# A change to a kernel

A Trainium2 kernel in raw Bass. Each change is traced through the code before it is run; then its result is given, and at the end why.

## The inputs

From the reference program:

~~~python
kernel_name = 'mk_decoder_preln_d4_seqx_r8_60c2d7'
~~~

The reference program's inputs, by name, type and shape:

~~~text
x: float32 [8, 256, 128]
ctx_1024: float32 [8, 64, 128]
mask_SxS2_bk1: bool [256, 64]
mask_BxS2_bk0: bool [8, 64]
mask_BxS2_bf1: bool [8, 64]
L0_attn_wq: float32 [128, 128]
L0_attn_wk: float32 [128, 128]
L0_attn_wv: float32 [128, 128]
L0_attn_wo: float32 [128, 128]
L0_attn_pope_bias: float32 [16, 8]
L0_xattn_W_q: float32 [128, 128]
L0_xattn_b_q: float32 [128]
L0_xattn_W_k: float32 [128, 128]
L0_xattn_b_k: float32 [128]
L0_xattn_W_v: float32 [128, 128]
L0_xattn_b_v: float32 [128]
L0_ffn_ln_g: float32 [128]
L0_ffn_ln_b: float32 [128]
L0_ffn_router_w: float32 [128, 8]
L0_ffn_up_W: float32 [8, 128, 512]
L0_ffn_up_b: float32 [8, 512]
L0_ffn_down_W: float32 [8, 512, 128]
L0_ffn_down_b: float32 [8, 128]
L0_ffn_spec0_W: float32 [2, 512, 512]
L0_ffn_spec0_b: float32 [2, 512]
L0_ffn_ln0_g: float32 [2, 512]
L0_ffn_ln0_b: float32 [2, 512]
L0_ffn_spec1a_W: float32 [2, 512, 256]
L0_ffn_spec1a_b: float32 [2, 256]
L0_ffn_spec1b_W: float32 [2, 256, 512]
L0_ffn_spec1b_b: float32 [2, 512]
L0_ffn_ln1_g: float32 [2, 512]
L0_ffn_ln1_b: float32 [2, 512]
L0_ffn_spec2_W: float32 [2, 512, 512]
L0_ffn_spec2_b: float32 [2, 512]
L1_attn_A_log: float32 [128, 16]
L1_attn_B_p: float32 [128, 16]
L1_attn_C_p: float32 [128, 16]
L1_attn_D_p: float32 [128]
L1_attn_W_dt: float32 [128, 128]
L1_attn_b_dt: float32 [128]
L1_xattn_q_w: float32 [128, 128]
L1_xattn_q_b: float32 [128]
L1_xattn_kv_w: float32 [256, 128]
L1_xattn_kv_b: float32 [256]
L1_xattn_proj_w: float32 [128, 128]
L1_xattn_proj_b: float32 [128]
L1_ffn_w_gate: float32 [512, 128]
L1_ffn_w_up: float32 [512, 128]
L1_ffn_w_down: float32 [128, 512]
L2_attn_Wq: float32 [1024, 128]
L2_attn_Wk: float32 [256, 128]
L2_attn_Wv: float32 [256, 128]
L2_attn_Wo: float32 [128, 1024]
L2_attn_Wkc: float32 [16, 64]
L2_attn_Wg_slc: float32 [16, 128]
L2_attn_Wg_swa: float32 [16, 128]
L2_xattn_Wq: float32 [128, 128]
L2_xattn_bq: float32 [128]
L2_xattn_Wk: float32 [128, 128]
L2_xattn_bk: float32 [128]
L2_xattn_Wv: float32 [128, 128]
L2_xattn_bv: float32 [128]
L2_xattn_Wo: float32 [128, 128]
L2_xattn_bo: float32 [128]
L2_xattn_w1: float32 [64, 3]
L2_xattn_b1: float32 [64]
L2_xattn_w2: float32 [64, 64]
L2_xattn_b2: float32 [64]
L2_xattn_w3: float32 [1, 64]
L2_xattn_b3: float32 [1]
L2_ffn_Wg: float32 [128, 1]
L2_ffn_Wq: float32 [128, 128]
L2_ffn_Wk: float32 [128, 128]
L2_ffn_Wv: float32 [128, 128]
L2_ffn_Wo: float32 [128, 128]
L3_attn_wq: float32 [128, 128]
L3_attn_wk: float32 [128, 32]
L3_attn_wv: float32 [128, 32]
L3_attn_wo: float32 [128, 128]
L3_xattn_g1: float32 [128]
L3_xattn_b1: float32 [128]
L3_xattn_g2: float32 [128]
L3_xattn_b2: float32 [128]
L3_xattn_Wq: float32 [128, 1024]
L3_xattn_Wkv: float32 [128, 2048]
L3_xattn_Wo: float32 [1024, 128]
L3_xattn_bo: float32 [128]
L3_ffn_Wr: float32 [128, 8]
L3_ffn_W1: float32 [8, 128, 512]
L3_ffn_W2: float32 [8, 512, 128]
~~~

## The kernel

This version passes the check below. Parts that the changes do not touch are left out, as marked.

~~~python
from contextlib import ExitStack
from itertools import zip_longest
import numpy as np
import concourse.bass as bass
from concourse import mybir
F32 = mybir.dt.float32
BF16 = mybir.dt.bfloat16
U8 = mybir.dt.uint8
U32 = mybir.dt.uint32
I32 = mybir.dt.int32
ALU = mybir.AluOpType
ACT = mybir.ActivationFunctionType
AX = mybir.AxisListType
B, S, D, SC = 8, 256, 128, 64
QT = S // 128
NT = B * QT
H = 16
# ... lines 18 to 20 left out
class Weights:
    def __init__(self, nc, name, dram, at):
        self.nc, self.dram, self.at = nc, dram, at
        self.stack = ExitStack()
        self.sb = self.stack.enter_context(nc.sbuf_tensor(f"{name}_weights", [128, dram.shape[1]], F32))
        self.loaded = nc.alloc_semaphore(f"{name}_weights_loaded")
# ... lines 27 to 35 left out
class Stage:
    def __init__(self, nc, name):
        self.nc, self.name = nc, name
        self.stack = ExitStack()
        self.sems = []
    def sb(self, name, shape, dt=F32):
        return self.stack.enter_context(self.nc.sbuf_tensor(f"{self.name}_{name}", shape, dt))
    def ps(self, name, shape=(128, 512), dt=F32):
        return self.stack.enter_context(self.nc.psum_tensor(f"{self.name}_{name}", list(shape), dt))
    def sem(self, name):
        s = self.nc.alloc_semaphore(f"{self.name}_{name}")
        self.sems.append(s)
        return s
# ... lines 49 to 52 left out
class Ring:
    def __init__(self, st, name, banks, uses):
        self.banks = [st.ps(f"{name}{i}") for i in range(banks)]
        self.filled = [st.sem(f"{name}{i}_filled") for i in range(banks)]
        self.freed = [st.sem(f"{name}{i}_freed") for i in range(banks)]
        self.n = banks
        self.per = [(uses - i + banks - 1) // banks for i in range(banks)]
    def bank(self, k):
        return self.banks[k % self.n]
    def full(self, k):
        return self.filled[k % self.n]
    def free(self, k):
        return self.freed[k % self.n]
# ... lines 66 to 68 left out
    def wait_free(self, eng, b, k):
        eng.wait_ge(self.free(k), b * self.per[k % self.n] + k // self.n + 1)
    def wait_filled(self, eng, b, k):
        eng.wait_ge(self.full(k), b * self.per[k % self.n] + k // self.n + 1)
    def wait_emptied(self, eng, b, k):
        eng.wait_ge(self.free(k), b * self.per[k % self.n] + k // self.n + 2)
# ... lines 75 to 80 left out
class Lane:
    def __init__(self, st, lane=0, lanes=1, tag=None):
        tag = f"lane{lane}_" if tag is None else tag
        self.nc, self.lane, self.lanes = st.nc, lane, lanes
        self.sb = lambda name, *a: st.sb(tag + name, *a)
        self.ps = lambda name, *a: st.ps(tag + name, *a)
        self.sem = lambda name: st.sem(tag + name)
# ... lines 88 to 95 left out
class Norm:
    def __init__(self, st, x, of=None):
        self.x, self.nc, self.of = x, st.nc, of
        self.batch = st.batch if isinstance(st, Lane) else lambda i: i
        if of:
            st = Lane(st, tag="again_")
        self.stats = st.sb("stats", [128, QT, 6])
        self.mv = st.sb("mv", [128, QT, 2])
        self.veps = st.sb("veps", [128, QT])
        self.rstd = st.sb("rstd", [128, QT])
        self.neghalf = st.sb("neghalf", [128, QT])
        self.xn = st.sb("xn", [128, QT, D])
        self.mv_done = st.sem("mv_done")
        self.veps_done = st.sem("veps_done")
        self.rstd_done = st.sem("rstd_done")
        self.xn_done = st.sem("xn_done")
        self.half_set = st.sem("half_set")
# ... lines 113 to 117 left out
    def take_moments(self, eng, i):
# ... lines 119 to 123 left out
        for t in range(QT):
            eng.bn_aggr(self.mv[:, t, :], self.stats[:, t, :]).then_inc(self.mv_done, 1)
# ... lines 126 to 140 left out
class SelfLane:
    LAG, PR = 2, 3
    SR = 2
    def __init__(self, st, lane, lanes, g, w, ktab, spec):
        self.g, self.w, self.ktab, self.spec = g, w, ktab, spec
        self.d, self.NG, self.causal = spec["d"], spec["groups"], spec["causal"]
        self.nq, self.nk, self.kreps = spec["qchunks"], spec["kchunks"], spec["heads_of_kchunk"]
        self.gates, self.rope = spec["gates"], spec["rope"]
        self.NP = H // 2
        self.NI = self.NP * QT
# ... lines 151 to 155 left out
        self.CH = self.nq + self.nk
# ... lines 157 to 162 left out
        self.share = self.nk * self.kreps == H
        self.act_tile = 1 if self.causal else 0
        st = Lane(st, lane, lanes)
        self.batch = st.batch
        self.R = Ring(st, "r", self.SR, self.SCORES + self.NI)
        self.T = Ring(st, "t", 2, self.OUT + 1)
        self.nrm = Norm(st, g["x"])
        self.xnT = st.sb("xnT", [128, S])
        self.q_sb = st.sb("q", [128, self.nq, S])
        self.k_sb = st.sb("k", [128, self.nk, S])
        self.tmp = st.sb("tmp", [128, 2 if self.rope else self.CH, 2, S])
        self.kbd = st.sb("kbd", [128, self.nk * self.kreps, S])
        self.v_sb = st.sb("v", [128, QT, self.NG, 5 * self.MW] if self.dense else [128, QT, self.nv // self.d, self.MW])
        self.P = [st.sb(f"p{i}", [128, 2, S]) for i in range(self.PR)]
        self.PT = [st.sb(f"pt{i}", [128, 2, QT, S]) for i in range(self.NB)]
        self.OT = st.sb("ot", [128, 1 if self.dense else self.NG, S])
        self.nmax = st.sb("nmax", [128, self.PR, 2])
        self.sums = st.sb("sums", [128, self.PR, 2])
        self.rec = st.sb("rec", [128, self.PR, 2])
        self.weight = st.sb("weight", [128, self.PR, 2])
        self.gate = st.sb("gate", [128, QT, 2, H])
        self.gsum = st.sb("gsum", [128, QT, H])
        self.parts, self.joined = st.sem("parts"), st.sem("joined")
        self.soft_abs, self.soft_exp, self.soft_ln = st.sem("soft_abs"), st.sem("soft_exp"), st.sem("soft_ln")
        self.soft_sum = st.sem("soft_sum")
        self.kbd_pool, self.kbd_vector, self.v_set = st.sem("kbd_pool"), st.sem("kbd_vector"), st.sem("v_set")
        self.kbd_scalar = st.sem("kbd_scalar")
# ... lines 190 to 211 left out
    def pool_start(self, pool, b):
        yield
        for k in range(1, self.CH + 1):
            if self.rope:
# ... lines 216 to 222 stand in the diff
        if not self.rope:
            yield
            for c in range(self.nk):
                self.lone_keys(pool, b, c)
            yield
    def pool_items(self, pool, b, first, end):
        for s in range(first, end):
            i = s - 1
            if 0 <= i < self.NI:
# ... lines 232 to 235 left out
                pool.tensor_tensor(P[:, :, 0:n], P[:, :, 0:n],
                                   by[:, i % self.PR, :].unsqueeze(2).to_broadcast([128, 2, n]),
# ... lines 238 to 240 left out
            yield
    def lone_keys(self, pool, b, c):
# ... lines 243 to 249 stand in the diff
                               self.w("kmask")[:, j:j + 2].unsqueeze(2).to_broadcast([128, 2, S]),
                               ALU.mult).then_inc(self.kbd_pool, 1)
    def lone_keys_vector(self, v, b, c):
        kreps = self.kreps
        v.wait_ge(self.joined, b * self.CH + self.nq + c + 1)
        for j in range(kreps):
            h = c * kreps + j
            if h // 2 % 3 == 0:
                one = v.tensor_scalar(self.kbd[:, h, :], self.k_sb[:, c, :], self.w("kmask")[:, j:j + 1], None, ALU.mult)
                if h % 2:
                    one.then_inc(self.kbd_vector, 1)
    def lone_keys_scalar(self, act, b, c):
        kreps = self.kreps
# ... lines 263 to 269 stand in the diff
    def tensor_start(self, pe, b):
        R, w, g, nv, xnT = self.R, self.w, self.g, self.nv, self.xnT
# ... lines 272 to 305 left out
    def tensor_items(self, pe, b, first, end):
        R, T, g, w, NI, LAG = self.R, self.T, self.g, self.w, self.NI, self.LAG
        for i in range(first, end):
            if i == 0:
                pe.wait_ge(self.joined, b * self.CH + self.nq)
            if i < NI:
                u, qt = divmod(i, QT)
                n = self.keys_of(qt)
                kh = self.khead(2 * u)
                if self.share:
# ... lines 316 to 322 stand in the diff
                mm = pe.matmul(so, self.q_sb[:, u * self.nq // self.NP, qt * 128:qt * 128 + 128],
                               self.kbd[:, kh:kh + 2, 0:n], start=True, stop=not self.causal)
                if self.causal:
                    mm = pe.matmul(so[:, :, n - 128:n], g["identb"][:, :],
                                   g["tri"][:, :].unsqueeze(1).to_broadcast([128, 2, 128]),
                                   start=False, stop=True)
                mm.then_inc(R.full(k), 1)
# ... lines 330 to 355 left out
    def products(self, pe, b, gr):
        T, MW, k = self.T, self.MW, self.group_use(gr)
# ... lines 358 to 360 left out
        for u in range(gr * self.per_group, (gr + 1) * self.per_group):
            for hh in range(2):
                h = 2 * u + hh
                j = h % (128 // MW)
                row = MW * gr if self.dense else MW * j
# ... lines 366 to 373 left out
    def pt_copy(self, copy, eng, b, j):
        T = self.T
        u, qt = divmod(j, QT)
# ... lines 377 to 389 left out
    def soft_exponential(self, act, b, k):
        a = self.tmp[:, k - 1, 0, :]
        act.wait_ge(self.soft_abs, b * self.CH + k)
        act.activation(a, a, ACT.Exp, scale=-1.0).then_inc(self.soft_exp, 1)
    def scalar_start(self, act, b):
        R, CH = self.R, self.CH
        R.wait_filled(act, b, 0)
        act.activation(self.xnT[:, :], R.bank(0)[:, 0:S], ACT.Copy).then_inc(R.free(0), 1)
        yield
        for k in range(1, CH + 1):
            if not self.rope:
                R.wait_filled(act, b, k)
# ... lines 402 to 408 stand in the diff
                           .rearrange("p (t g h) -> p t g h", t=QT, g=2), ACT.Exp, scale=-1.0)\
                .then_inc(R.free(self.G_USE), 1)
        if self.rope and self.share:
            for c in range(self.nk):
                self.lone_keys_scalar(act, b, c)
        yield
        if not self.rope:
            self.soft_exponential(act, b, CH)
            yield
            act.wait_ge(self.soft_exp, b * CH + CH)
# ... lines 419 to 424 left out
    def scalar_items(self, act, b, first, end):
        R, T, NI, LAG = self.R, self.T, self.NI, self.LAG
# ... lines 427 to 446 left out
    def vector_start(self, v, b):
        R, CH, w = self.R, self.CH, self.w
        SCALE = self.d ** -0.5
        yield
        for k in range(1, CH + 1):
            R.wait_filled(v, b, k)
            if self.rope:
                part = self.tmp[:, (k - 1) % 2, :, :]
                scale = SCALE if k <= self.nq else 1.0
                if k > 2:
                    v.wait_ge(self.joined, b * CH + k - 2)
# ... lines 458 to 460 left out
                v.wait_ge(self.parts, b * CH + k)
                v.sem_inc(R.free(k), 1)
            else:
                v.wait_ge(self.soft_abs, b * CH + k)
# ... lines 465 to 509 left out
    def vector_items(self, v, b, first, end):
        R, T, NI, LAG, x = self.R, self.T, self.NI, self.LAG, self.g["x"]
        for i in range(first, end):
# ... lines 513 to 523 left out
            if 0 <= j < NI:
# ... lines 525 to 527 left out
                if self.gates:
                    u, qt = divmod(j, QT)
# ... lines 530 to 547 left out
    NI = H // 2 * QT
# ... lines 549 to 556 left out
def self_attention(nc, g, name, wts, spec):
    LANES = 2
    nk, rope = spec["kchunks"], spec["rope"]
    st = Stage(nc, name)
# ... lines 561 to 565 left out
    lanes = [SelfLane(st, n, LANES, g, w, ktab, spec) for n in range(LANES)]
    with nc.Block(f"{name}_block") as block:
# ... lines 568 to 584 left out
        def _(act):
            if not rope:
                act.wait_ge(tables, 1)
                act.activation(phase[:, 1, :], phase[:, 0, :], ACT.Sin).then_inc(tables, 1)
                act.activation(phase[:, 2, :], phase[:, 0, :], ACT.Sin, scale=0.5).then_inc(tables, 1)
            batches(act, [(ln.scalar_start, ln.scalar_items, ln.STEPS) for ln in lanes])
        @block.vector
        def _(v):
            v.wait_ge(loaded, 16)
            if not rope:
# ... lines 595 to 612 left out
                v.wait_ge(tables, 3 + nk)
# ... lines 614 to 620 left out
class CrossLane:
    HI = 8
# ... lines 623 to 631 stand in the diff
        self.T = Ring(st, "t", 2, 4 if self.stats else self.I0 + NI + 3)
        self.scores = [st.ps(f"s{i}") for i in range(self.SR)]
        self.nrm = Norm(st, g["x"])
        self.xnT = st.sb("xnT", [128, S])
        self.q_sb = st.sb("q", [128, S])
        self.kbd = st.sb("kbd", [128, H, SC])
        self.ctx2 = st.sb("ctx2", [128, 2, SC])
        self.vbd = st.sb("vbd", [128, 2 * (128 + 16)])
        self.P = st.sb("p", [128, NI, HI, SC])
        self.sq = st.sb("sq", [128, NI, HI, SC]) if self.stats else None
        self.PT = st.sb("pt", [128, H // 2, S])
        self.OT = st.sb("ot", [128, S])
        self.over = st.sb("over", [128, S])
        self.top = st.sb("top", [128, NI, HI])
# ... lines 646 to 651 stand in the diff
        self.s_filled, self.top_done, self.sub_done = st.sem("s_filled"), st.sem("top_done"), st.sem("sub_done")
        self.kmask_done = st.sem("kmask_done")
        self.exp_done, self.sum_done, self.rec_done = st.sem("exp_done"), st.sem("sum_done"), st.sem("rec_done")
        self.p_done, self.sq_done, self.rows_done = st.sem("p_done"), st.sem("sq_done"), st.sem("rows_done")
        self.added = st.sem("added")
    def sync_setup(self, sp):
        self.T.credit(sp)
        sp.sem_inc(self.sub_done, self.SR)
# ... lines 660 to 668 left out
    def pool(self, pool, b):
        HI, NI, P = self.HI, self.NI, self.P
        pool.wait_ge(self.kmask_done, b + 1)
        self.lone_keys(pool, b, 1).then_inc(self.kbd_pool, 1)
# ... lines 673 to 684 left out
    def tensor(self, pe, b):
        HI, NI, T, w, g = self.HI, self.NI, self.T, self.w, self.g
# ... lines 687 to 690 left out
        mm.then_inc(T.full(self.XT), 1)
        yield
# ... lines 693 to 702 stand in the diff
            if i == 0:
                T.wait_emptied(pe, b, self.Q)
            if i < NI:
                t, hh = divmod(i, 2)
                if i < 2:
                    pe.wait_ge(self.kbd_pool if i else self.kbd_vector, b + 1)
                pe.wait_ge(self.sub_done, b * NI + i + 1)
                bank = self.scores[i % self.SR]
                mm = pe.matmul(bank[:, :], self.q_sb[:, t * 128:t * 128 + 128],
                               self.kbd[:, hh * HI:hh * HI + HI, :], start=True, stop=(self.mode != "plain"))
                if self.mode == "plain":
                    mm = pe.matmul(bank[:, :].rearrange("p (h k) -> p h k", h=HI), g["onesb"][:, :],
# ... lines 715 to 720 stand in the diff
                T.wait_free(pe, b, self.I0 + i)
                for m in range(4):
                    mm = pe.transpose(T.bank(self.I0 + i)[:, m * 128:m * 128 + 128],
                                      self.P[:, i, 2 * m:2 * m + 2, :], g["ident"][:, :])
# ... lines 725 to 731 stand in the diff
            for f in range(3):
                for t in range(QT):
                    mm = pe.matmul(T.bank(k)[0:64, 0:H], self.w1s[:, f * 64:f * 64 + 64],
                                   self.row[:, f, 2 * t:2 * t + 2, :], start=(n == 0), stop=(n == 3 * QT - 1))
# ... lines 736 to 738 left out
        else:
            k = self.I0 + NI
            pe.wait_ge(self.v_half, 2 * b + 2)
            T.wait_emptied(pe, b, k - 2)
            T.wait_emptied(pe, b, k - 1)
            for n, left in enumerate((self.vbd, w("ones"))):
                T.wait_free(pe, b, k + n)
                for m in range(4):
                    for gr in range(2):
                        at = (128 * gr + 32 * m) if n == 0 else 32 * gr
                        mm = pe.matmul(T.bank(k + n)[32 * m:32 * m + 32, 0:S], left[:, at:at + 32],
                                       self.PT[:, 4 * gr + m, :], start=(gr == 0), stop=(gr == 1),
                                       tile_position=(0, 32 * m))
# ... lines 752 to 761 left out
    def scalar(self, act, b):
        NI, T = self.NI, self.T
        T.wait_filled(act, b, self.XT)
        act.activation(self.xnT[:, :], T.bank(self.XT)[:, 0:S], ACT.Copy).then_inc(T.free(self.XT), 1)
        yield
        T.wait_filled(act, b, self.Q)
        act.activation(self.q_sb[:, :], T.bank(self.Q)[:, 0:S], ACT.Identity, scale=self.SCALE[self.mode],
# ... lines 769 to 774 stand in the diff
                act.activation(self.sq[:, i, :, :], self.P[:, i, :, :], ACT.Square, bias=self.g["minus_mean"][:, :])\
                    .then_inc(self.sq_done, 1)
            i = s - 2
            if 0 <= i < NI and not self.stats:
                t, hh = divmod(i, 2)
                T.wait_filled(act, b, self.I0 + i)
                act.activation(self.PT[:, 4 * hh:4 * hh + 4, t * 128:t * 128 + 128],
# ... lines 782 to 787 left out
            yield
    def vector(self, v, b):
# ... lines 790 to 814 stand in the diff
            if i < NI:
                v.wait_ge(self.s_filled, b * NI + i + 1)
# ... lines 817 to 824 stand in the diff
                src = self.row[:, 1, i, :] if self.stats else self.top[:, i, :]
                v.wait_ge(self.top_done, b * NI + i + 1)
                v.tensor_tensor(P[:, i, :, :], sv, src.unsqueeze(2).to_broadcast([128, HI, SC]),
                                ALU.subtract).then_inc(self.sub_done, 1)
            i = s - 2
            if 0 <= i < NI and self.stats:
                v.wait_ge(self.exp_done, b * NI + i + 1)
                v.tensor_reduce(self.sums[:, i, :], P[:, i, :, :], AX.X, ALU.add).then_inc(self.sum_done, 1)
                v.wait_ge(self.sum_done, b * NI + i + 1)
                v.reciprocal(self.rec[:, i, :], self.sums[:, i, :]).then_inc(self.rec_done, 1)
# ... lines 835 to 841 stand in the diff
                self.nrm.norm_rows(v, b + 1)
            yield
        if self.stats:
            k = self.I0
            T.wait_filled(v, b, k)
            v.tensor_copy(g["hidden"][:, c, :], T.bank(k)[0:64, 0:H]).then_inc(T.free(k), 1)
            yield
        else:
# ... lines 850 to 861 left out
            v.tensor_tensor(x[:, bass.ds(QT * c, QT), :], x[:, bass.ds(QT * c, QT), :],
                            w("ob").unsqueeze(1).to_broadcast([128, QT, D]), ALU.add).then_inc(self.added, 1)
            yield
    SCALE = {"plain": (D // H) ** -0.5, "stats": (D // H) ** -0.5, "tempered": 1.0}
def cross_attention(nc, g, name, wts, mode):
    LANES = 2
    SCALE = CrossLane.SCALE[mode]
    st = Stage(nc, name)
    w, loaded = wts.of, wts.loaded
    kT = st.sb("kT", [128, B, SC])
    qbias = st.sb("qbias", [128, 1])
# ... lines 873 to 879 stand in the diff
        def _(sp):
# ... lines 881 to 892 left out
        def _(pe):
            pe.wait_ge(loaded, 16)
            pe.matmul(kps[:, :], w("k"), g["ctxT"][:, :, :], start=True, stop=True).then_inc(kT_filled, 1)
# ... lines 896 to 901 left out
        def _(act):
            act.wait_ge(loaded, 16)
            act.activation(qbias[:, :], w("qb"), ACT.Copy, scale=SCALE).then_inc(set_up, 1)
# ... lines 905 to 911 left out
        def _(v):
            v.wait_ge(loaded, 16)
            if mode == "stats":
                for f, n in enumerate((SC * S, S, (SC - 1) * S)):
                    v.tensor_scalar(w1s[:, f * 64:f * 64 + 64], w("w1")[:, f * 64:f * 64 + 64], 1.0 / n, None,
# ... lines 917 to 919 left out
                ln.nrm.take_moments(v, 0)
# ... lines 921 to 926 stand in the diff
def temperature(nc, g, wts):
    st = Stage(nc, "temp")
    loaded = wts.loaded
    ps = st.ps("ps")
    N = B * H
# ... lines 932 to 938 left out
    def w(key, rows=64):
        return wts.of(key)[0:rows, :]
    with nc.Block("temp_block") as block:
        @block.scalar
        def _(act):
# ... lines 944 to 949 left out
            act.activation(lt[:, :], lt[:, :], ACT.Exp, scale=-1.0).then_inc(clipped, 1)
# ... lines 951 to 975 left out
class L0_xattn_lane:
    XT, Q, V, SCORES, PTURNED, OUT = 0, 1, 2, 3, 4, 5
    def __init__(self, st, lane, lanes, g, w, kT, qbias, keep, fill):
        self.g, self.w, self.kT, self.qbias, self.keep, self.fill = g, w, kT, qbias, keep, fill
        st = Lane(st, lane, lanes)
        self.batch = st.batch
        self.T = Ring(st, "t", 2, self.OUT + QT)
        self.nrm = Norm(st, g["x"])
        self.xnT = st.sb("xnT", [128, S])
        self.q_sb = st.sb("q", [128, S])
        self.ctx1 = st.sb("ctx1", [128, 2, SC])
        self.v_sb = st.sb("v", [2 * SC, D])
        self.P = st.sb("p", [128, QT, SC])
        self.P2 = st.sb("p2", [128, QT, SC])
        self.PT = st.sb("pt", [QT * SC, 128])
        self.top = st.sb("top", [128, QT])
        self.sums = st.sb("sums", [128, QT])
        self.rec = st.sb("rec", [128, QT])
        self.ctx1_done, self.masked, self.top_done = st.sem("ctx1_done"), st.sem("masked"), st.sem("top_done")
        self.less_top, self.exp_done, self.sum_done = st.sem("less_top"), st.sem("exp_done"), st.sem("sum_done")
        self.rec_done, self.p_done = st.sem("rec_done"), st.sem("p_done")
# ... lines 997 to 1000 left out
        T, w = self.T, self.w
# ... lines 1002 to 1035 left out
        T = self.T
# ... lines 1037 to 1052 left out
        T, w, P, x, c = self.T, self.w, self.P, self.g["x"], self.batch(b)
        v.tensor_copy(self.ctx1[:, :, :], self.g["ctxT"][:, c, :].unsqueeze(1).to_broadcast([128, 2, SC]))\
# ... lines 1055 to 1088 left out
def L0_xattn(nc, g, wts):
    LANES = 4
    st = Stage(nc, "l0x")
    w, loaded = wts.of, wts.loaded
    qbias = st.sb("qbias", [128, 1])
    kT = st.sb("kT", [128, B, SC])
# ... lines 1095 to 1099 left out
    lanes = [L0_xattn_lane(st, n, LANES, g, w, kT, qbias, keep, fill) for n in range(LANES)]
# ... lines 1101 to 1145 left out
class L1_ffn_lane:
# ... lines 1147 to 1149 left out
    def __init__(self, st, lane, lanes, g, wq, wmean):
        self.g, self.wq, self.wmean = g, wq, wmean
        F, FC = self.F, self.FC
        st = Lane(st, lane, lanes)
        self.batch = st.batch
        self.nrm = Norm(st, g["x"])
        self.amax = st.sb("amax", [128, QT])
        self.ascale = st.sb("ascale", [128, QT])
        self.xr = st.sb("xr", [128, QT, D])
        self.xr2 = st.sb("xr2", [128, QT, D])
        self.xq = st.sb("xq", [128, QT, D], BF16)
        self.xqT = st.sb("xqT", [128, S], BF16)
        self.back = st.sb("back", [128, QT, 3])
        self.gate = st.sb("gate", [128, QT, F])
        self.h = st.sb("h", [128, QT, F])
        self.hr = st.sb("hr", [128, QT, F])
        self.hq = st.sb("hq", [128, QT, F], BF16)
        self.hqT = st.sb("hqT", [128, QT, FC, 128], BF16)
        self.hmax = st.sb("hmax", [128, QT])
        self.hscale = st.sb("hscale", [128, QT])
        self.tps = st.ps("tps", (128, 1024), BF16)
        self.gps, self.ups, self.yps = st.ps("gps"), st.ps("ups"), st.ps("yps")
        self.xstep, self.xq_done = st.sem("xstep"), st.sem("xq_done")
        self.xT_filled, self.xT_done = st.sem("xT_filled"), st.sem("xT_done")
        self.g_filled, self.u_filled = st.sem("g_filled"), st.sem("u_filled")
        self.gate_done, self.h_done = st.sem("gate_done"), st.sem("h_done")
        self.hstep, self.hq_done = st.sem("hstep"), st.sem("hq_done")
        self.hT_filled, self.hT_done = st.sem("hT_filled"), st.sem("hT_done")
        self.y_filled, self.y_done = st.sem("y_filled"), st.sem("y_done")
# ... lines 1179 to 1183 left out
        for bank, n, sem in ((self.gps, 0, self.g_filled), (self.ups, 1, self.u_filled)):
# ... lines 1185 to 1299 left out
    LANES = 2
    F = L1_ffn_lane.F
    st = Stage(nc, "l1f")
# ... lines 1303 to 1310 left out
    lanes = [L1_ffn_lane(st, n, LANES, g, wq, wmean) for n in range(LANES)]
# ... lines 1312 to 1366 left out
    LANES = 4
# ... lines 1368 to 1370 left out
    st = Stage(nc, "l1a")
# ... lines 1372 to 1384 left out
    lanes = [Lane(st, n, LANES) for n in range(LANES)]
# ... lines 1386 to 1483 left out
            v.tensor_tensor(BA[:, :], BA[:, :], w("B"), ALU.mult).then_inc(aset, 1)
# ... lines 1485 to 1488 left out
            v.tensor_scalar(diag_D[:, :], ident[:, :], w("D"), None, ALU.mult).then_inc(cols_done, 1)
# ... lines 1490 to 1558 left out
class L2_ffn_lane:
    C, HI = S // 2, 4
    NI = H // HI
    SR = 2
    XT, GATE, PICK, QK, V, SELT, ITEM = 0, 1, 2, 3, 4, 5, 6
    AV, SUM, PROJ, BACK = ITEM + NI, ITEM + NI + 1, ITEM + NI + 2, ITEM + NI + 3
    GS = 5
    def __init__(self, st, lane, lanes, g, w):
        self.g, self.w = g, w
        C, NI, HI = self.C, self.NI, self.HI
        st = Lane(st, lane, lanes)
        self.batch = st.batch
        self.T = Ring(st, "t", 2, self.BACK + 1)
        self.scores = [st.ps(f"s{i}") for i in range(self.SR)]
        self.nrm = Norm(st, g["x"])
        self.xnT = st.sb("xnT", [128, S])
        self.gates = st.sb("gates", [128, S])
        self.junk = st.sb("junk", [128, 3 * QT, S])
        self.own = st.sb("own", [128, QT])
        self.above = st.sb("above", [128, QT])
        self.equal = st.sb("equal", [128, QT])
        self.rank = st.sb("rank", [128, QT])
        self.sel = st.sb("sel", [128, QT, C])
        self.selT = st.sb("selT", [C, S])
        self.picked = st.sb("picked", [128, C])
        self.q_sb = st.sb("q", [128, C])
        self.k_sb = st.sb("k", [128, C])
        self.kbd = st.sb("kbd", [128, H, C])
        self.v_sb = st.sb("v", [C, 4, 160])
        self.P = st.sb("p", [128, NI, HI, C])
        self.PT = st.sb("pt", [C, NI, HI, C])
        self.OT = st.sb("ot", [128, C])
        self.o_sb = st.sb("o_sb", [C, D])
        self.top = st.sb("top", [128, NI, HI])
        self.over = st.sb("over", [128, C])
        self.v_set, self.gstep, self.sel_done = st.sem("v_set"), st.sem("gstep"), st.sem("sel_done")
        self.kbd_vector, self.kbd_pool = st.sem("kbd_vector"), st.sem("kbd_pool")
        self.s_filled, self.top_done = st.sem("s_filled"), st.sem("top_done")
        self.sub_done, self.exp_done = st.sem("sub_done"), st.sem("exp_done")
# ... lines 1598 to 1602 left out
        T, C, HI, NI = self.T, self.C, self.HI, self.NI
# ... lines 1604 to 1613 left out
    def tensor(self, pe, b):
        T, C, HI, NI, w, ident, sel = self.T, self.C, self.HI, self.NI, self.w, self.g["ident"], self.sel
        XT, GATE, PICK, QK, V, SELT, ITEM = self.XT, self.GATE, self.PICK, self.QK, self.V, self.SELT, self.ITEM
# ... lines 1617 to 1660 left out
        for k, left in ((self.AV, lambda i: self.v_sb[:, i, :]), (self.SUM, lambda i: w("ones"))):
            T.wait_free(pe, b, k)
            for i in range(NI):
                for m in range(HI):
                    mm = pe.matmul(T.bank(k)[32 * i:32 * i + 32, 0:C], left(i)[:, 32 * m:32 * m + 32],
                                   self.PT[:, i, m, :], start=(m == 0), stop=(m == HI - 1),
                                   tile_position=(0, 32 * i))
# ... lines 1668 to 1680 left out
    def scalar(self, act, b):
        T, C, HI, NI = self.T, self.C, self.HI, self.NI
        XT, GATE, PICK, QK, SELT, ITEM = self.XT, self.GATE, self.PICK, self.QK, self.SELT, self.ITEM
# ... lines 1684 to 1715 left out
    def vector(self, v, b):
        T, C, HI, NI, GS, w, ident = self.T, self.C, self.HI, self.NI, self.GS, self.w, self.g["ident"]
# ... lines 1718 to 1754 left out
        for s in range(NI + 2):
            i = s
            if i < NI:
                v.wait_ge(self.s_filled, b * NI + i + 1)
                v.tensor_reduce(self.top[:, i, :], self.scores[i % self.SR][:, :].rearrange("p (h k) -> p h k", h=HI),
                                AX.X, ALU.max).then_inc(self.top_done, 1)
            i = s - 1
            if 0 <= i < NI:
                v.wait_ge(self.top_done, b * NI + i + 1)
# ... lines 1764 to 1783 left out
def L2_ffn(nc, g, wts):
    LANES = 2
    st = Stage(nc, "l2f")
    w, loaded = wts.of, wts.loaded
    lanes = [L2_ffn_lane(st, n, LANES, g, w) for n in range(LANES)]
    with nc.Block("l2f_block") as block:
        @block.sync
        def _(sp):
            for ln in lanes:
                ln.T.credit(sp)
                sp.sem_inc(ln.sub_done, ln.SR)
# ... lines 1795 to 1824 left out
class L3_xattn_lane:
    d, NP, INNER = 64, H // 2, 1024
    NI = NP * QT
    K = SC + S
    LAG, PR = 2, 3
    XT, Q0 = 0, 1
    K0 = Q0 + 4
# ... lines 1832 to 1834 left out
    OUT = I0 + 4 * NP
    def __init__(self, st, lane, lanes, g, w, cnT):
        self.g, self.w, self.cnT = g, w, cnT
        NP, K = self.NP, self.K
        st = Lane(st, lane, lanes)
        self.batch = st.batch
        self.T = Ring(st, "t", 2, self.OUT + 1)
        self.scores = st.ps("s", (128, 1024))
        self.nrm = Norm(st, g["x"])
        self.nrm2 = Norm(st, g["x"], of=self.nrm)
# ... lines 1845 to 1851 stand in the diff
        self.Pc = [st.sb(f"pc{i}", [128, 2, SC]) for i in range(self.PR)]
        self.PT = [st.sb(f"pt{i}", [128, 2, QT, S]) for i in range(2)]
        self.PTc = [st.sb(f"ptc{i}", [128, S]) for i in range(2)]
        self.OT = st.sb("ot", [128, NP, S])
        self.nmax = st.sb("nmax", [128, self.PR, 2])
        self.sums = st.sb("sums", [128, self.PR, 2])
        self.rec = st.sb("rec", [128, self.PR, 2])
        self.ctx2_done, self.vc_half, self.v_set = st.sem("ctx2_done"), st.sem("vc_half"), st.sem("v_set")
        self.s_filled, self.max_done, self.exp_done = st.sem("s_filled"), st.sem("max_done"), st.sem("exp_done")
        self.rec_done, self.p_done, self.added = st.sem("rec_done"), st.sem("p_done"), st.sem("added")
# ... lines 1862 to 1865 left out
    def sync_setup(self, sp):
        self.T.credit(sp)
        sp.sem_inc(self.exp_done, 1)
# ... lines 1869 to 1889 left out
    def tensor(self, pe, b):
        T, w, g, xnT, NI, NP, LAG, K = self.T, self.w, self.g, self.xnT, self.NI, self.NP, self.LAG, self.K
# ... lines 1892 to 1908 left out
        for c in range(NP):
# ... lines 1910 to 1913 left out
            pe.matmul(T.bank(k)[:, SC:K], wk, xnT[:, :], start=True, stop=True).then_inc(T.full(k), 1)
# ... lines 1915 to 1922 left out
        pe.wait_ge(self.ctx2_done, b + 1)
# ... lines 1924 to 1931 left out
        for i in range(NI + LAG + 1):
            if i < NI:
                u, qt = divmod(i, QT)
                n = self.keys_of(qt)
# ... lines 1936 to 1943 stand in the diff
            j = i - LAG - 1
# ... lines 1945 to 1947 left out
            if 0 <= j < NI:
                u, qt = divmod(j, QT)
                nb = qt + 1
# ... lines 1951 to 1975 left out
    def products(self, pe, b, u):
        T, k = self.T, self.use_of(u, 3)
# ... lines 1978 to 1982 left out
        for hh in range(2):
            for kt in range(QT):
                mm = pe.matmul(o[64 * hh:64 * hh + 64, 128 * kt:S], self.v_sb[:, kt, 2 * u + hh, :],
                               self.PT[u % 2][:, hh, kt, 128 * kt:S], start=False, stop=(kt == QT - 1),
                               tile_position=(0, 64 * hh), skip_group_check=True)
        mm.then_inc(T.full(k), 1)
    def scalar(self, act, b):
        T, w, NI, LAG, K = self.T, self.w, self.NI, self.LAG, self.K
# ... lines 1991 to 1994 left out
        for n in range(4):
            k = self.Q0 + n
            T.wait_filled(act, b, k)
            act.activation(self.q_sb[:, 2 * n:2 * n + 2, :], T.bank(k)[:, :].rearrange("p (c q) -> p c q", c=2),
                           ACT.Copy, scale=self.d ** -0.5).then_inc(T.free(k), 1)
            yield
# ... lines 2001 to 2010 stand in the diff
            k = self.V0 + n
            T.wait_filled(act, b, k)
            act.activation(self.v_sb[:, t, 8 * hf:8 * hf + 8, :],
                           T.bank(k)[:, :].rearrange("p (h d) -> p h d", d=self.d), ACT.Copy).then_inc(T.free(k), 1)
# ... lines 2015 to 2017 left out
        for i in range(NI + LAG + 1):
            if i < NI:
                n, m = self.keys_of(i % QT), i % self.PR
                act.wait_ge(self.max_done, b * NI + i + 1)
                if i >= self.PR:
                    u, qt = divmod(i - self.PR, QT)
                    T.wait_filled(act, b, self.use_of(u, 2 * qt))
# ... lines 2025 to 2034 left out
        T, k, nb = self.T, self.use_of(u, qt), qt + 1
# ... lines 2036 to 2042 left out
    def vector(self, v, b):
        T, w, x, NI, LAG, K, c0 = self.T, self.w, self.g["x"], self.NI, self.LAG, self.K, self.batch(b)
        v.tensor_copy(self.ctx2[:, :, :], self.cnT[:, c0, :].unsqueeze(1).to_broadcast([128, 2, SC]))\
            .then_inc(self.ctx2_done, 1)
        yield
        for n in range(4):
            yield
# ... lines 2050 to 2059 stand in the diff
        for hf in range(2):
            k = self.VC0 + hf
# ... lines 2062 to 2071 left out
        for i in range(NI + LAG + 1):
# ... lines 2073 to 2078 left out
            if i < NI:
                n = self.keys_of(i % QT)
                v.wait_ge(self.s_filled, b * NI + i + 1)
                v.tensor_reduce(self.nmax[:, i % self.PR, :],
                                self.scores[:, :].rearrange("p (j k) -> p j k", j=2)[:, :, 0:n],
                                AX.X, ALU.max, negate=True).then_inc(self.max_done, 1)
# ... lines 2085 to 2089 left out
            if 0 <= j < NI:
                u, qt = divmod(j, QT)
# ... lines 2092 to 2114 left out
        v.tensor_tensor(x[:, bass.ds(QT * c0, QT), :], x[:, bass.ds(QT * c0, QT), :],
                        w("ob").unsqueeze(1).to_broadcast([128, QT, D]), ALU.add).then_inc(self.added, 1)
        yield
def L3_xattn(nc, g, wts):
    LANES = 2
    CT = B * SC // 128
    st = Stage(nc, "l3x")
# ... lines 2122 to 2131 left out
    lanes = [L3_xattn_lane(st, n, LANES, g, w, cnT) for n in range(LANES)]
    cps = lanes[0].scores
    with nc.Block("l3x_block") as block:
# ... lines 2135 to 2164 left out
        def _(act):
            act.wait_ge(loaded, 16)
            act.wait_ge(cfilled, 1)
            act.activation(cnT[:, :, :], cps[:, 0:CT * 128].rearrange("p (b k) -> p b k", b=B), ACT.Identity,
                           scale=w("g2"), bias=w("b2")).then_inc(cn_done, 1)
# ... lines 2170 to 2208 left out
    st = Stage(nc, name)
    w, loaded = wts.of, wts.loaded
    LANES = 4
    lanes = [Lane(st, n, LANES) for n in range(LANES)]
# ... lines 2213 to 2453 left out
    st = Stage(nc, name)
# ... lines 2455 to 2468 left out
    at = {label: k for k, label in enumerate(order)}
    R = Ring(st, "r", 8, len(order))
# ... lines 2471 to 2487 left out
    more = st.sb("more", [128, QT, E, E])
    same = st.sb("same", [128, QT, E, E])
# ... lines 2490 to 2680 left out
                    v.tensor_tensor(same[:, t, :, :], same[:, t, :, :], w("earlier").rearrange("p (j i) -> p j i", i=E),
                                    ALU.mult).then_inc(rt, 1)
# ... lines 2683 to 2768 left out
    at, n = {}, 0
    for key, a in parts.items():
        at[key] = (n, a.shape[1])
# ... lines 2772 to 2816 left out
    a, at = pack({"q": i[p + "W_q"].T, "qb": i[p + "b_q"][:, None], "k": i[p + "W_k"].T, "kb": i[p + "b_k"][:, None],
                  "v": i[p + "W_v"].T, "vb": rows_of(i[p + "b_v"])})
# ... lines 2819 to 2828 left out
def pack_L2_ffn(i):
    p = "L2_ffn_"
    before = np.concatenate([np.arange(S)[None, :] < 128 * t + np.arange(128)[:, None] for t in range(QT)], 1)
    return pack({"gate": np.broadcast_to(i[p + "Wg"], (128, 128)), "q": i[p + "Wq"], "k": i[p + "Wk"],
                 "v": i[p + "Wv"], "o": i[p + "Wo"], "kmask": heads_on(128, 8, 16), "ones": np.tile(np.repeat([1, 0], [8, 32]), (128, 4)),
# ... lines 2834 to 2840 left out
    a, at = pack({"r": i["L3_ffn_Wr"], "expert": rows_of(np.tile(np.arange(8), NT)),
                  "below": np.arange(128)[:, None] < np.arange(128)[None, :]})
# ... lines 2843 to 2846 left out
    of = lambda a: np.concatenate(list(a), 1)
# ... lines 2848 to 2878 left out
def program(nc, stages, dram, ats, x_in, out):
    with ExitStack() as ctx:
# ... lines 2881 to 2892 left out
        ctxT = kept("ctxT", [128, B, SC])
        minus_mean = kept("minus_mean", [128, 1])
        st = Stage(nc, "in")
# ... lines 2896 to 2949 left out
        st = Stage(nc, "out")
# ... lines 2951 to 2971 left out
def build(nc, arrays, ats, stages):
    dram = {n: nc.dram_tensor(n, list(a.shape), mybir.dt.from_np(a.dtype), kind="ExternalInput").ap()
# ... lines 2974 to 2984 left out
~~~

## The check

Each version is built for the chip and then run in the instruction-level simulator with its race detector on. The run must end, and the outputs must be finite and agree with the reference within bounds. A version can fail by a data race, a semaphore race, a deadlock, NaN or inf, wrong values, a read of memory that it has not written, or a refusal by the build. The simulator fills memory that was never written with NaN and refuses most reads of bytes that still belong to an earlier tile.

## Change 1, to the kernel above

~~~diff
--- before.py
+++ after.py
@@ -216,7 +216,7 @@
                 part = self.tmp[:, (k - 1) % 2, :, :]
                 pool.wait_ge(self.parts, b * self.CH + k)
                 pool.tensor_tensor(self.chunk(k), part[:, 0, :], part[:, 1, :], ALU.add).then_inc(self.joined, 1)
-                if k > self.nq:
+                if k > self.nq and self.share:
                     self.lone_keys(pool, b, k - 1 - self.nq)
             yield
         yield
@@ -243,7 +243,7 @@
         kreps = self.kreps
         pool.wait_ge(self.joined, b * self.CH + self.nq + c + 1)
         for j in range(0, kreps, 2):
-            if self.share and (c * kreps + j) // 2 % 3 != 2:
+            if (c * kreps + j) // 2 % 3 != 2:
                 continue
             pool.tensor_tensor(self.kbd[:, c * kreps + j:c * kreps + j + 2, :],
                                self.k_sb[:, c, :].unsqueeze(1).to_broadcast([128, 2, S]),
@@ -263,7 +263,7 @@
         act.wait_ge(self.joined, b * self.CH + self.nq + c + 1)
         for j in range(kreps):
             h = c * kreps + j
-            if h // 2 % 3 == 1:
+            if not self.share or h // 2 % 3 == 1:
                 one = act.activation(self.kbd[:, h, :], self.k_sb[:, c, :], ACT.Identity, scale=self.w("kmask")[:, j:j + 1])
                 if h % 2:
                     one.then_inc(self.kbd_scalar, 1)
@@ -316,7 +316,7 @@
                     by, turn = (self.kbd_vector, self.kbd_scalar, self.kbd_pool), kh // 2 % 3
                     pe.wait_ge(by[turn], b * ((self.NP + 2 - turn) // 3) + kh // 6 + 1)
                 else:
-                    pe.wait_ge(self.kbd_pool, b * (self.nk * self.kreps // 2) + kh // 2 + 1)
+                    pe.wait_ge(self.kbd_scalar, b * (self.nk * self.kreps // 2) + kh // 2 + 1)
                 k = self.SCORES + i
                 R.wait_free(pe, b, k)
                 so = R.bank(k)[:, :].rearrange("p (j k) -> p j k", j=2)[:, :, 0:n]
@@ -402,7 +402,11 @@
                 act.activation(self.tmp[:, k - 1, 0, :], R.bank(k)[:, 0:S], ACT.Abs).then_inc(self.soft_abs, 1)
                 if k > 1:
                     self.soft_exponential(act, b, k - 1)
-            yield
+            if not self.share and k > self.nq + 1:
+                self.lone_keys_scalar(act, b, k - 2 - self.nq)
+            yield
+        if not self.share:
+            self.lone_keys_scalar(act, b, self.nk - 1)
         if self.gates:
             R.wait_filled(act, b, self.G_USE)
             act.activation(self.gate[:, :, :, :], R.bank(self.G_USE)[:, 0:QT * 2 * H]
@@ -623,9 +627,10 @@
     NI = QT * H // HI
     SR = 2
     XT, Q, V, I0 = 0, 1, 2, 3
-    def __init__(self, st, lane, lanes, g, w, kT, qbias, w1s, mode):
+    def __init__(self, st, lane, lanes, g, w, kT, ksum, qbias, w1s, mode):
         self.g, self.w, self.kT, self.qbias, self.w1s, self.mode = g, w, kT, qbias, w1s, mode
         self.stats = mode == "stats"
+        self.ksum = ksum
         st = Lane(st, lane, lanes)
         self.batch = st.batch
         HI, NI = self.HI, self.NI
@@ -646,6 +651,8 @@
         self.sums = st.sb("sums", [128, NI, HI])
         self.rec = st.sb("rec", [128, NI, HI])
         self.row = st.sb("row", [128, 3, NI, HI]) if self.stats else None
+        self.kbd_sum = st.sb("kbd_sum", [128, H]) if self.stats else None
+        self.kbd_summed = st.sem("kbd_summed")
         self.kmask = st.sb("kmask", [128, H])
         self.kbd_vector, self.kbd_pool, self.ctx2_done = st.sem("kbd_vector"), st.sem("kbd_pool"), st.sem("ctx2_done")
         self.v_set, self.v_half = st.sem("v_set"), st.sem("v_half")
@@ -693,10 +700,11 @@
         T.wait_emptied(pe, b, self.XT)
         T.wait_free(pe, b, self.Q)
         pe.matmul(T.bank(self.Q)[:, 0:S], w("q"), self.xnT[:, :], start=True, stop=True).then_inc(T.full(self.Q), 1)
-        pe.wait_ge(self.ctx2_done, b + 1)
-        T.wait_free(pe, b, self.V)
-        pe.matmul(T.bank(self.V)[:, 0:D], self.ctx2[:, :, :], w("v"), start=True, stop=True)\
-            .then_inc(T.full(self.V), 1)
+        if not self.stats:
+            pe.wait_ge(self.ctx2_done, b + 1)
+            T.wait_free(pe, b, self.V)
+            pe.matmul(T.bank(self.V)[:, 0:D], self.ctx2[:, :, :], w("v"), start=True, stop=True)\
+                .then_inc(T.full(self.V), 1)
         yield
         for s in range(NI + 3):
             i = s
@@ -715,6 +723,13 @@
                                    g["pad"][:, self.batch(b), :].unsqueeze(1).to_broadcast([128, HI, SC]),
                                    start=False, stop=True)
                 mm.then_inc(self.s_filled, 1)
+            if s == 1 and self.stats:
+                pe.wait_ge(self.kbd_summed, b + 1)
+                T.wait_free(pe, b, self.V)
+                for t in range(QT):
+                    mm = pe.matmul(T.bank(self.V)[:, t * H:t * H + H], self.q_sb[:, t * 128:t * 128 + 128],
+                                   self.kbd_sum[:, :], start=True, stop=True)
+                mm.then_inc(T.full(self.V), 1)
             i = s - 2
             if 0 <= i < NI and not self.stats:
                 pe.wait_ge(self.exp_done, b * NI + i + 1)
@@ -725,7 +740,9 @@
                 mm.then_inc(T.full(self.I0 + i), 1)
             yield
         if self.stats:
-            pe.wait_ge(self.rows_done, b * 3 * NI + 3 * NI)
+            T.wait_emptied(pe, b, self.V)
+            pe.wait_ge(self.top_done, b * NI + NI)
+            pe.wait_ge(self.rows_done, b * NI + NI)
             k = self.I0
             T.wait_free(pe, b, k)
             n = 0
@@ -769,6 +786,10 @@
                        bias=self.qbias[:, :]).then_inc(T.free(self.Q), 1)
         yield
         for s in range(NI + 3):
+            if s == 1 and self.stats:
+                T.wait_filled(act, b, self.V)
+                act.activation(self.row[:, 0, :, :], T.bank(self.V)[:, 0:QT * H].rearrange("p (i h) -> p i h", h=self.HI),
+                               ACT.Copy).then_inc(T.free(self.V), 1)
             i = s - 3
             if i >= 0 and self.stats:
                 act.wait_ge(self.p_done, b * NI + i + 1)
@@ -790,25 +811,31 @@
         HI, NI, T, w, g, P = self.HI, self.NI, self.T, self.w, self.g, self.P
         d = D // H
         x, c = g["x"], self.batch(b)
-        v.tensor_copy(self.ctx2[:, :, :], g["ctxT"][:, c, :].unsqueeze(1).to_broadcast([128, 2, SC]))\
-            .then_inc(self.ctx2_done, 1)
+        if not self.stats:
+            v.tensor_copy(self.ctx2[:, :, :], g["ctxT"][:, c, :].unsqueeze(1).to_broadcast([128, 2, SC]))\
+                .then_inc(self.ctx2_done, 1)
         if self.mode == "tempered":
             v.tensor_tensor(self.kmask[:, :], w("kmask"), g["factor"][:, c, :], ALU.mult).then_inc(self.kmask_done, 1)
         else:
             v.tensor_copy(self.kmask[:, :], w("kmask")).then_inc(self.kmask_done, 1)
         v.wait_ge(self.kmask_done, b + 1)
         self.lone_keys(v, b, 0).then_inc(self.kbd_vector, 1)
-        yield
-        T.wait_filled(v, b, self.V)
-        for j in range(2):
+        if self.stats:
+            T.wait_free(v, b, self.V)
+            v.tensor_tensor(self.kbd_sum[:, :], w("kmask"), self.ksum[:, bass.ds(c, 1)].to_broadcast([128, H]), ALU.mult)\
+                .then_inc(self.kbd_summed, 1)
+        yield
+        for j in range(0 if self.stats else 2):
+            T.wait_filled(v, b, self.V)
             lo = 64 * j
             vv = T.bank(self.V)[lo:lo + 64, 0:D].rearrange("p (g m j e) -> p g m j e", g=2, j=2, e=d)[:, :, :, j, :]
             bb = w("vb")[lo:lo + 64, :].rearrange("p (g m j e) -> p g m j e", g=2, j=2, e=d)[:, :, :, j, :]
             to = self.vbd[lo:lo + 64, :].rearrange("p (g x) -> p g x", g=2)[:, :, 0:128]
             to = to.rearrange("p g (m c) -> p g m c", c=32)[:, :, :, d * j:d * j + d]
             v.tensor_tensor(to, vv, bb, ALU.add).then_inc(self.v_half, 1)
-        v.wait_ge(self.v_half, 2 * b + 2)
-        v.sem_inc(T.free(self.V), 1)
+        if not self.stats:
+            v.wait_ge(self.v_half, 2 * b + 2)
+            v.sem_inc(T.free(self.V), 1)
         yield
         for s in range(NI + 3):
             i = s
@@ -817,8 +844,6 @@
                 sv = self.scores[i % self.SR][:, :].rearrange("p (h k) -> p h k", h=HI)
                 dst = self.row[:, 1, i, :] if self.stats else self.top[:, i, :]
                 v.tensor_reduce(dst, sv, AX.X, ALU.max).then_inc(self.top_done, 1)
-                if self.stats:
-                    v.tensor_reduce(self.row[:, 0, i, :], sv, AX.X, ALU.add).then_inc(self.rows_done, 1)
             i = s - 1
             if 0 <= i < NI:
                 sv = self.scores[i % self.SR][:, :].rearrange("p (h k) -> p h k", h=HI)
@@ -835,7 +860,7 @@
             i = s - 3
             if i >= 0 and self.stats:
                 v.wait_ge(self.sq_done, b * NI + i + 1)
-                v.tensor_reduce(self.row[:, 2, i, :], self.sq[:, i, :, :], AX.X, ALU.add).then_inc(self.rows_done, 2)
+                v.tensor_reduce(self.row[:, 2, i, :], self.sq[:, i, :, :], AX.X, ALU.add).then_inc(self.rows_done, 1)
             if s == NI + 1:
                 self.nrm.take_moments(v, b + 1)
             if s == NI + 2:
@@ -873,7 +898,9 @@
     w1s = st.sb("w1s", [128, 3 * 64]) if mode == "stats" else None
     set_up, w1s_done = st.sem("set_up"), st.sem("w1s_done")
     kT_filled, kT_done = st.sem("kT_filled"), st.sem("kT_done")
-    lanes = [CrossLane(st, n, LANES, g, w, kT, qbias, w1s, mode) for n in range(LANES)]
+    ksum = st.sb("ksum", [128, B]) if mode == "stats" else None
+    ksum_done = st.sem("ksum_done")
+    lanes = [CrossLane(st, n, LANES, g, w, kT, ksum, qbias, w1s, mode) for n in range(LANES)]
     kps = lanes[0].scores[0]
     with nc.Block(f"{name}_block") as block:
         @block.sync
@@ -921,6 +948,9 @@
             for ln in lanes:
                 ln.nrm.norm_rows(v, 0)
             v.wait_ge(kT_done, 1)
+            if mode == "stats":
+                v.tensor_reduce(ksum[:, :], kT[:, :, :], AX.X, ALU.add).then_inc(ksum_done, 1)
+                v.wait_ge(ksum_done, 1)
             with v.Fori(0, B // LANES) as i:
                 in_turn(*(ln.vector(v, i) for ln in lanes))
     st.close()
@@ -1845,7 +1875,7 @@
         self.xnT = st.sb("xnT", [128, S])
         self.ctx2 = st.sb("ctx2", [128, 2, SC])
         self.q_sb = st.sb("q", [128, NP, S])
-        self.kbd = st.sb("kbd", [128, H, K])
+        self.k_sb = st.sb("k", [128, NP, K])
         self.v_sb = st.sb("v", [128, QT, H, self.d])
         self.vc = st.sb("vc", [128, NP, 128])
         self.P = [st.sb(f"p{i}", [128, 2, K]) for i in range(self.PR)]
@@ -1936,8 +1966,9 @@
                 pe.wait_ge(self.exp_done, b * NI + i + 1)
                 for j in range(2):
                     so = self.scores[:, j * 512:j * 512 + n]
-                    pe.matmul(so, self.q_sb[:, u, qt * 128:qt * 128 + 128], self.kbd[:, 2 * u + j, 0:n],
-                              start=True, stop=False)
+                    lo = self.d * j
+                    pe.matmul(so, self.q_sb[lo:lo + 64, u, qt * 128:qt * 128 + 128], self.k_sb[lo:lo + 64, u, 0:n],
+                              start=True, stop=False, tile_position=(lo, 0))
                     pe.matmul(so[:, n - 128:n], g["identb"][:, :], g["tri"][:, :], start=False, stop=False)
                     mm = pe.matmul(so[:, 0:SC], g["onesb"][:, :], g["hide"][:, c0, :], start=False, stop=True)
                 mm.then_inc(self.s_filled, 1)
@@ -2001,10 +2032,7 @@
         for c in range(self.NP):
             if c % 2:
                 T.wait_filled(act, b, self.K0 + c)
-                for j in range(2):
-                    kk = act.activation(self.kbd[:, 2 * c + j, :], T.bank(self.K0 + c)[:, 0:K], ACT.Copy,
-                                        scale=w("kmask")[:, j:j + 1])
-                kk.then_inc(T.free(self.K0 + c), 1)
+                act.activation(self.k_sb[:, c, :], T.bank(self.K0 + c)[:, 0:K], ACT.Copy).then_inc(T.free(self.K0 + c), 1)
             yield
         for n in range(2 * QT):
             t, hf = divmod(n, 2)
@@ -2050,10 +2078,7 @@
         for c in range(self.NP):
             if c % 2 == 0:
                 T.wait_filled(v, b, self.K0 + c)
-                for j in range(2):
-                    kk = v.tensor_scalar(self.kbd[:, 2 * c + j, :], T.bank(self.K0 + c)[:, 0:K],
-                                         w("kmask")[:, j:j + 1], None, ALU.mult)
-                kk.then_inc(T.free(self.K0 + c), 1)
+                v.tensor_copy(self.k_sb[:, c, :], T.bank(self.K0 + c)[:, 0:K]).then_inc(T.free(self.K0 + c), 1)
             yield
         for n in range(2 * QT):
             yield
~~~

### Trace

1. Hunks in order.
- `pool_start`: keys on Pool only when `share`.
- `lone_keys` (self): Pool always writes only pairs with turn 2.
- `lone_keys_scalar`: writes every head when not `share`.
- `tensor_items`: the non-share wait moves from `kbd_pool` to `kbd_scalar`.
- `scalar_start`: non-share keys are built inside the chunk loop and once after it.
- CrossLane: adds `ksum`, `kbd_sum` and `kbd_summed`; stats mode drops ctx2/V and reuses ring use V for row sums. ScalarE copies them to `row[:,0]`. `rows_done` now counts NI.
- `cross_attention`: `ksum` is reduced from `kT`.
- L3: `kbd [128,16,320]` becomes `k_sb [128,8,320]`, and the score matmul contracts 64 rows at `tile_position=(lo, 0)`.

2. Non-share coverage. For `k > nq+1` the call is `c = k-2-nq`, so k = nq+2 gives c=0 and k = CH gives c = nk-2. The call after the loop gives nk-1. Every c is covered once. Each odd h increments once, giving nk·kreps/2 per batch. This equals the stride in `b * (self.nk * self.kreps // 2) + kh // 2 + 1`. An even head's write precedes the odd head's increment on ScalarE's strict FIFO, so a pair is complete when its count arrives.

3. Can ScalarE block for ever there? At k = nq+2 it waits `joined >= b*CH+nq+1`. With rope, Pool posts that after `parts`. VectorE posts `parts` after R use nq+1, and needs only `joined` k-2. The chunk loop of neither asks anything of ScalarE beyond the xnT copy already issued. The last call waits for joined CH, which also precedes the gate use. The two lanes take turns, and lane 1's xnT copy is issued before either lane reaches its key waits. No cycle appears with rope.

4. What if a spec has neither rope nor share? Then ScalarE would wait for `joined` before `soft_exponential(act, b, CH)`, and Pool would still write turn-2 pairs. The specs and lines 419 to 424 are left out. No printed line shows such a spec, so this remains a risk without a finding.

5. Overwrites. ScalarE rewrites `kbd` for b+1 only after its `wait_filled` on use 0 of b+1, which PE posts after all of batch b's score matmuls in program order. Pool rewrites `k_sb` after `parts` of b+1. That chain runs through PE's projection and its wait on ScalarE's xnT copy, later in ScalarE's order than the old key reads. Both are ordered. `w("kmask")` is read after `joined`, which descends from the loaded weights. The [128,1] scale operand is legal.

6. Cross stats ring. T has 4 uses on 2 banks, so per = [2,2]; V=2 is on bank 0. At b=0 the credit gives free[0]=1, and ScalarE's XT copy makes 2. `wait_free(V)` needs 0+1+1=2. PE writes and filled[0] goes from 1 to 2; ScalarE waits for 2, copies, and free[0]=3. `wait_emptied(V)` needs 0+1+2=3. The next batch's XT needs 2+0+1=3. At b=3 the corresponding values are 8, 8 and 9. The counts agree, and increments of free[0] after the credit all come from ScalarE.

7. Does `T.wait_free(v, b, self.V)` hang VectorE? It needs XT copied in b. PE's transpose needs xn of b, prepared at s = NI+2 of the previous trip or before the loop, hence earlier than this wait. PE posts XT before asking for `kbd_vector` or `kbd_summed`. It closes. The same wait orders the `kbd_sum` write behind PE's V matmul of b-1, since XT of b follows it.

8. PE at s=1. Score 1 needs `sub_done >= b*NI+2`, met at b=0 by the SR=2 credit. Then come `kbd_summed`, and two matmuls with stationary [128,128] and moving [128,16], written to columns 0:16 and 16:32. Each has start and stop set. The second start clears the bank's bits and not its data; nothing accumulates later, so the first result survives. One increment on the last matmul is sound, since matmuls complete in order. `q_sb` was awaited at i=0.

9. Are the values the same? The stats scores have no pad term (only "plain" adds one), so the sum over keys of q·k·mask equals q·(mask·ksum). Column t·16+hh·8+h is i·8+h with i=2t+hh, matching `"p (i h) -> p i h"` with h=8. `ksum` [128,8] is the reduction of kT [128,8,64] over X. It follows `kT_done`, and VectorE waits for `ksum_done` before use. `ds(c,1)` gives [128,1], broadcast to 16. All memory is fp32 SBUF, so the operands are legal.

10. Final stats matmuls read three row planes. Plane 0 is guarded by `wait_emptied(V)`, plane 1 by `top_done >= b*NI+NI`, and plane 2 by `rows_done >= b*NI+NI`, now one increment each for NI rows. Next batch, ScalarE rewrites plane 0 after PE's V fill, behind the old reads. The removed `ctx2_done`, `v_half` and V wait go together: PE's only printed waits on them are under `not self.stats` or in the `else`. In the other modes, the V wait simply occurs twice with the same value.

11. ScalarE's V wait at s=1 needs PE scores 0 and 1 and VectorE's sum, none of which needs an exponential. PE's s=2 waits for `sub_done` b*NI+3, supplied by VectorE's reduce and subtract. No cycle.

12. L3 bytes. Old 16·320·4=20480, new 10240 per lane; space shrinks. VectorE copies even c and ScalarE odd c, each increments its own `T.free(self.K0 + c)` once, and both may read PSUM. PE's wait for the last copies before the scores lies in lines left out, but its free counts are unchanged. The overwrite for b+1 follows K0+c filled, which PE issues after the old score matmuls.

13. Row tiles. For j=0 both operands start at partition 0 with position (0,0); for j=1 both start at 64 with (64,0). The output starts at partition 0, column 0. The Trainium skill's TensorE page asks exactly that match. Do two row tiles meet in one bank? j=0 writes columns 0:n, in the first bank; j=1 starts at 512 fp32, the second bank. Between them come two full-array matmuls. The PSUM page's collision concerns different row tiles of one tiling mode in one bank; here each bank gets only its own row tile, then full-array accumulation. M=128, so start covers all four quadrants and the mask terms add correctly.

14. L3 values. Formerly kmask column j removed the other head's 64 rows; contracting only rows 64j to 64j+63 gives the same sum if those mask entries are ones. The L3 mask's packing is left out, but `products` uses the same 64-row head layout and d=64. Nothing printed contradicts it.

15. Weighing. No hunk yields a followed failure. The riskiest new access is the `row[:,0]` plane written by ScalarE and read by PE, closed by `T.wait_emptied(pe, b, self.V)`. Remaining doubt concerns an unseen spec without rope or share, and 64-row tiles mixed with full-array accumulation. The forecast is that the version passes.

Verdict before the run: it passes the check (chance of passing: 82 in 100).

### Result

The version passed the check.

## Why change 1 passed

A near version failed with a data race:

~~~text
PsumBankConflict: PSUM bank conflict (core 0): PE WRITE(l2a_lane0_r0) and the earlier PE WRITE(l2a_lane0_r0) both use PSUM bank 0, partitions 0-31, and nothing orders them: the earlier instruction is PE instruction #3620 and engine PE is only synchronized with PE instructions through #3616. PSUM collision: two Tensor Engine matmuls from different row tiles (stationary operands at SBUF partitions 0 and 64, tiling mode 64x128) write the same PSUM bank quadrant (partitions 0-127 and 0-127) without ordering. The PE array runs different row tiles of one tiling mode concurrently; on trn2 this is NRT error 1004 (PSUM_COLLISION) at 4 or more fp32 columns per matmul and silently wrong sums at 1-2 col [cut]
~~~

From that version to this one (the hunks that bear on the fault; 3 others are left out):

~~~diff
--- before.py
+++ after.py
@@ -172,5 +172,5 @@
         self.k_sb = st.sb("k", [128, self.nk, S])
         self.tmp = st.sb("tmp", [128, 2 if self.rope else self.CH, 2, S])
-        self.kbd = st.sb("kbd", [128, H, S]) if self.share else None
+        self.kbd = st.sb("kbd", [128, self.nk * self.kreps, S])
         self.v_sb = st.sb("v", [128, QT, self.NG, 5 * self.MW] if self.dense else [128, QT, self.nv // self.d, self.MW])
         self.P = [st.sb(f"p{i}", [128, 2, S]) for i in range(self.PR)]
@@ -264,5 +264,5 @@
         for j in range(kreps):
             h = c * kreps + j
-            if h // 2 % 3 == 1:
+            if not self.share or h // 2 % 3 == 1:
                 one = act.activation(self.kbd[:, h, :], self.k_sb[:, c, :], ACT.Identity, scale=self.w("kmask")[:, j:j + 1])
                 if h % 2:
@@ -317,17 +317,10 @@
                     pe.wait_ge(by[turn], b * ((self.NP + 2 - turn) // 3) + kh // 6 + 1)
                 else:
-                    pe.wait_ge(self.joined, b * self.CH + self.nq + kh // 2 + 1)
+                    pe.wait_ge(self.kbd_scalar, b * (self.nk * self.kreps // 2) + kh // 2 + 1)
                 k = self.SCORES + i
                 R.wait_free(pe, b, k)
                 so = R.bank(k)[:, :].rearrange("p (j k) -> p j k", j=2)[:, :, 0:n]
-                if self.share:
-                    mm = pe.matmul(so, self.q_sb[:, u * self.nq // self.NP, qt * 128:qt * 128 + 128],
-                                   self.kbd[:, kh:kh + 2, 0:n], start=True, stop=not self.causal)
-                else:
-                    for hh in range(2):
-                        lo = 64 * hh
-                        mm = pe.matmul(so[:, hh, :], self.q_sb[lo:lo + 64, u, qt * 128:qt * 128 + 128],
-                                       self.k_sb[lo:lo + 64, kh // 2, 0:n], start=True, stop=not self.causal,
-                                       tile_position=(lo, 0))
+                mm = pe.matmul(so, self.q_sb[:, u * self.nq // self.NP, qt * 128:qt * 128 + 128],
+                               self.kbd[:, kh:kh + 2, 0:n], start=True, stop=not self.causal)
                 if self.causal:
                     mm = pe.matmul(so[:, :, n - 128:n], g["identb"][:, :],
@@ -410,5 +403,9 @@
                 if k > 1:
                     self.soft_exponential(act, b, k - 1)
-            yield
+            if not self.share and k > self.nq + 1:
+                self.lone_keys_scalar(act, b, k - 2 - self.nq)
+            yield
+        if not self.share:
+            self.lone_keys_scalar(act, b, self.nk - 1)
         if self.gates:
             R.wait_filled(act, b, self.G_USE)
@@ -1970,6 +1967,7 @@
                 for j in range(2):
                     so = self.scores[:, j * 512:j * 512 + n]
-                    pe.matmul(so, self.q_sb[:, u, qt * 128:qt * 128 + 128], self.kbd[:, 2 * u + j, 0:n],
-                              start=True, stop=False)
+                    lo = self.d * j
+                    pe.matmul(so, self.q_sb[lo:lo + 64, u, qt * 128:qt * 128 + 128], self.k_sb[lo:lo + 64, u, 0:n],
+                              start=True, stop=False, tile_position=(lo, 0))
                     pe.matmul(so[:, n - 128:n], g["identb"][:, :], g["tri"][:, :], start=False, stop=False)
                     mm = pe.matmul(so[:, 0:SC], g["onesb"][:, :], g["hide"][:, c0, :], start=False, stop=True)
~~~

The place most open to breakage is the new L3 score matmul, where operands that start at `lo` give two row tiles, at partitions 0 and 64. What keeps it right is `so = self.scores[:, j * 512:j * 512 + n]`. 512 fp32 fill a 2 KiB bank and n is at most 320, so each row tile has its own bank. The two matmuls that add into each bank are full-array ones.

The near version used the same row tiles in self-attention, on `R.bank(k)[:, :].rearrange("p (j k) -> p j k", j=2)`. There both heads' 256 columns share one bank, through `so[:, hh, :]`. The message names `l2a_lane0_r0`, stationary operands at partitions 0 and 64, mode 64x128, and no ordering. The rule is in the message and in the Trainium skill's PSUM page: different row tiles of one tiling mode must not write one bank quadrant unordered. Disjoint columns do not help.

This version writes both heads with one 128-row matmul over `self.kbd[:, kh:kh + 2, 0:n]`, so no row tiles arise there. The masked keys this needs come from `lone_keys_scalar`, one increment per pair, matched by `b * (self.nk * self.kreps // 2) + kh // 2 + 1`. L3 row tiles sharing one bank: not run.

On a chip. No chip run of this version is shown, and a pass in the simulator leaves that open.

The trace in hindsight. The forecast was right. Step 13 decided it: it asked whether two row tiles meet in one bank and placed them at columns 0 and 512 of `scores`. Step 2 closed the full-array path's wait. The ring values in step 6 recount correctly: 2, 2, 3 at b=0 and 8, 8, 9 at b=3. Step 15 ranked the `row[:,0]` plane as riskiest, while the near run points at step 13's place.

Steps 3, 4, 12 and 14 leaned on left-out lines: the writers of `parts`, the specs, the wait before the L3 scores, and the mask packing. The pass settles in the simulator that the stages as run do not hang and that the 64-row contraction agrees.

To carry over. When a masked 128-row matmul is split into row tiles, check that unordered tiles of one tiling mode do not write the same PSUM bank quadrant: with M=128, two heads at columns 0 and 512 of fp32 do not, while two 256-column halves of one bank do.
